# A change to a kernel

A Trainium2 kernel in raw Bass. Each change is traced through the code before it is run; then its result is given, and at the end why.

## The inputs

The reference program's inputs, by name, type and shape:

~~~text
x: float32 [32, 64, 256]
ctx_2048: float32 [32, 64, 256]
mask_1xSxS2_ff0: float32 [1, 64, 64]
L0_attn_Wq: float32 [256, 256]
L0_attn_Wk: float32 [256, 128]
L0_attn_Wv: float32 [256, 128]
L0_attn_Wo: float32 [256, 256]
L0_attn_lam_q1: float32 [8]
L0_attn_lam_k1: float32 [8]
L0_attn_lam_q2: float32 [8]
L0_attn_lam_k2: float32 [8]
L0_attn_g: float32 [16]
L0_xattn_W: float32 [64, 64]
L0_ffn_select_weight: float32 [8, 256, 8]
L0_ffn_select_mean_diff: float32 [8, 256]
L0_ffn_imp_center: float32 [8]
L0_ffn_imp_slope: float32 [8]
L0_ffn_lora_update: float32 [8, 256, 8]
L0_ffn_lora_degen: float32 [8, 256, 8]
L0_ffn_bias_w: float32 [8, 256]
L0_ffn_debias_w: float32 [8, 256]
L1_attn_A_log: float32 [32]
L1_attn_D: float32 [32]
L1_attn_B_w: float32 [64, 256]
L1_attn_B_b: float32 [64]
L1_attn_C_w: float32 [64, 256]
L1_attn_C_b: float32 [64]
L1_attn_dt_w: float32 [32, 256]
L1_attn_dt_b: float32 [32]
L1_attn_out_w: float32 [256, 256]
L1_attn_out_b: float32 [256]
L1_xattn_Wq: float32 [256, 2048]
L1_xattn_bq: float32 [2048]
L1_xattn_Wk: float32 [256, 512]
L1_xattn_bk: float32 [512]
L1_xattn_Wv: float32 [256, 512]
L1_xattn_bv: float32 [512]
L1_xattn_Wo: float32 [2048, 256]
L1_xattn_qn_w: float32 [128]
L1_xattn_kn_w: float32 [128]
L1_ffn_Wg: float32 [8, 256, 256]
L1_ffn_Wu: float32 [8, 256, 256]
L1_ffn_Wd: float32 [8, 256, 256]
L1_ffn_Ga: float32 [2, 256, 64]
L1_ffn_Gb: float32 [2, 64, 256]
L1_ffn_Ua: float32 [2, 256, 64]
L1_ffn_Ub: float32 [2, 64, 256]
L1_ffn_Da: float32 [2, 256, 64]
L1_ffn_Db: float32 [2, 64, 256]
L1_ffn_Wr: float32 [256, 8]
L1_ffn_temperature: float32 [1]
~~~

## The kernel

This version passes the check below. Parts that the changes do not touch are left out, as marked.

~~~python
import math
from contextlib import ExitStack
import numpy as np
import concourse.bass as bass
from concourse import mybir
F32 = mybir.dt.float32
F32R = mybir.dt.float32r
BF16 = mybir.dt.bfloat16
ALU = mybir.AluOpType
ACT = mybir.ActivationFunctionType
AX = mybir.AxisListType
P = 128
BATCH, SEQ, E = 32, 64, 256
TILES = BATCH * SEQ // P
# ... lines 15 to 20 left out
class Core:
    def __init__(self, nc, ctx, dram):
        self.nc, self.ctx, self.dram = nc, ctx, dram
        self.psum = ctx.enter_context(nc.psum_tensor("psum", [P, 8, 512], F32))
        self.x = self.sb("x", [P, TILES, E])
        self.row_stats = self.sb("row_stats", [P, TILES, 6])
        self.ident = self.sb("ident", [P, P])
        self.semaphores = []
    def sb(self, name, shape, dtype=F32):
        return self.ctx.enter_context(self.nc.sbuf_tensor(name, shape, dtype))
    def sem(self, name):
        self.semaphores.append(self.nc.alloc_semaphore(name=name))
        return self.semaphores[-1]
    def end_sublayer(self):
        self.nc.clear_and_free_semaphores(self.semaphores)
        self.nc.all_engine_barrier()
        self.semaphores = []
    def sems(self, name, count):
# ... lines 39 to 44 stand in the diff
        sb = lambda name, shape: scope.enter_context(nc.sbuf_tensor(f"{stage}_{name}", shape, F32))
        self.core, self.count = core, count
        self.sum2, self.half = sb("sum2", [P, count]), sb("half", [P, count])
        self.spread, self.mean = sb("spread", [P, count]), sb("mean", [P, count])
        self.var, self.log_var = sb("var", [P, count]), sb("log_var", [P, count])
        self.rstd = sb("rstd", [P, count])
        self.eps = sb("ln_eps", [P, 1])
        self.moments = core.sem(f"{stage}_ln_moments")
        self.var_ready = core.sem(f"{stage}_ln_var")
        self.log_ready = core.sem(f"{stage}_ln_log")
        self.ready = core.sem(f"{stage}_ln_ready")
    def on_vector(self, dve):
        nc, stats = self.core.nc, self.core.row_stats[:, 0:self.count]
        nc.vector.memset(self.eps[:], LN_EPS)
        nc.vector.tensor_tensor(self.sum2[:], stats[:, :, 1], stats[:, :, 4], ALU.add).then_inc(self.moments, 1)
# ... lines 60 to 72 left out
    def normalise(self, out, t):
        return self.core.nc.vector.tensor_scalar(
            out, self.core.x[:, t, :], self.mean[:, bass.ts(t, 1)], self.rstd[:, bass.ts(t, 1)],
            ALU.subtract, ALU.mult)
class FirstRows:
    PARTS = 4
    def __init__(self, core):
        self.core = core
        self.x_loaded = core.sems("x_loaded", self.PARTS)
        self.ident_loaded = core.sem("ident_loaded")
        self.stats_done = core.sem("first_stats_done")
# ... lines 84 to 86 left out
    def on_sync(self, sp):
        core = self.core
        for g, tiles in enumerate(self.groups()):
            sp.dma_start(core.x[:, tiles, :], core.dram["x"].rearrange("(t p) e -> p t e", p=P)[:, tiles, :]).then_inc(self.x_loaded[g], 16)
        sp.dma_start(core.ident[:], core.dram["ident"]).then_inc(self.ident_loaded, 16)
    def on_vector(self, dve):
        core = self.core
        for g, tiles in enumerate(self.groups()):
            dve.wait_ge(self.x_loaded[g], 16)
            for t in range(tiles.start, tiles.stop):
                core.nc.vector.bn_stats(core.row_stats[:, t, :], core.x[:, t, :]).then_inc(self.stats_done, 1)
        dve.wait_ge(self.stats_done, TILES)
C_HEADS, C_HD = 8, 8
HALF_HEADS = C_HEADS // 2
PARTS = 3
# ... lines 102 to 106 left out
RING = 4
# ... lines 108 to 111 left out
class FeatureStacks:
# ... lines 113 to 119 left out
    def store(self, sp, name, tile, term, part):
        to = self.dram[name].rearrange("(a d) g f -> a g d f", d=C_HD)[term, bass.ts(tile, 2 * C_HEADS)]
        return sp.dma_start(to, part)
# ... lines 123 to 126 left out
    def load_q(self, sp, tile, slot, done):
        of = self.dram["q_parts"][:, bass.ts(tile, 2 * C_HEADS), :].rearrange("p (b l h) f -> p b l (h f)", b=2, l=LANES)
        for lane in range(LANES):
            first = LANE * lane
            for a in range(PARTS):
                count = (PARTS - a) * C_HD
                sp.dma_start(self.q_stack[first:first + count, slot].rearrange("p b h f -> p b (h f)"), of[0:count, :, lane]).then_inc(done, 16)
                first += count
# ... lines 135 to 140 left out
def differential_attention(core, stacks):
    nc, dram, ps, ident = core.nc, core.dram, core.psum, core.ident
    with ExitStack() as scope:
        sb = lambda name, shape, dt=F32: scope.enter_context(nc.sbuf_tensor(f"da_{name}", shape, dt))
        sem = lambda name: core.sem(f"da_{name}")
        first_rows, ln = FirstRows(core), RowNorm(core, "da", scope)
# ... lines 147 to 184 left out
        rms_logs, rms_ready, scaled_ready, attnT_psum, attnT_ready, out_psum, x_ready, stats_done = (
            sem(n) for n in ("rms_logs", "rms_ready", "scaled_ready", "attnT_psum", "attnT_ready", "out_psum", "x_ready", "stats_done"))
# ... lines 187 to 205 left out
        def started(t, first):
            return not isinstance(t, int) or t >= first
# ... lines 208 to 210 left out
        def _(sp):
# ... lines 212 to 217 left out
            for g in range(0, TILES, RING):
                rows = dram["ctx"].rearrange("(t p) e -> p t e", p=P)[:, g:g + RING, :]
                sp.dma_start(context[:, g:g + RING], rows).then_inc(context_loaded, 16)
            for lane in range(LANES):
                sp.dma_start(stacks.k_stack[LANE * lane + MAX_ROW:LANE * lane + STACK_ROWS].rearrange("p r b h f -> p (r b h f)"), dram["fa_ones"]).then_inc(ones_loaded, 16)
            def store_keys(n):
                sp.wait_ge(k_split, n + 1)
                for term, a in enumerate(K_TERMS):
                    stacks.store(sp, "k_parts", n, term, k_parts[:, n, a]).then_inc(k_stored, 16)
# ... lines 227 to 229 left out
            for n in range(RING):
                sp.wait_ge(q_split, n + 1)
                for a in range(PARTS):
                    stacks.store(sp, "q_parts", n, a, stacks.parts[:, n, a]).then_inc(q_stored, 16)
# ... lines 234 to 247 left out
        def _(pool):
# ... lines 249 to 272 left out
            def turn(t, valid):
                if valid(t):
# ... lines 275 to 280 left out
                    for half in range(2):
                        rows = slice(64 * half, 64 * half + 64)
                        done = nc.gpsimd.tensor_copy(values[rows, :, :, half * 17:half * 17 + D_DV],
                                                     kept[rows, t].rearrange("p b (h d) -> p b h d", d=D_DV))
# ... lines 285 to 301 left out
        def _(act):
            act.preload_act_table_set(EXP_LN)
            ln.on_scalar(act)
            def turn(t, valid):
# ... lines 306 to 321 left out
                def exponentials(r):
                    act.wait_ge(shifted[r], t + 2)
                    nc.scalar.activation(probs[:, r], probs[:, r], ACT.Exp).then_inc(exp_done[r], 1)
# ... lines 325 to 332 left out
                if valid(t + 1):
                    exponentials(0)
# ... lines 335 to 344 left out
                if valid(t + 1):
                    exponentials(1)
# ... lines 347 to 358 left out
        def _(dve):
            first_rows.on_vector(dve)
            ln.on_vector(dve)
            nc.vector.memset(rms_eps[:], RMS_EPS)
            dve.wait_ge(ln.ready, 1)
            dve.sem_inc(x_ready, 1)
            by_head = lambda a: a.rearrange("p (h d) -> p h d", d=D_DV)
            scores = [ps[:, 2 + 2 * r:4 + 2 * r, :].rearrange("p b (h s) -> p (b h) s", s=SEQ) for r in range(2)]
            heads = ps[:, 6:8, :].rearrange("p r (g c) -> p r g c", c=64)
            sums = [heads[:, r, :, 0:34].rearrange("p g (h d) -> p g h d", d=17)[:, :, :, D_DV] for r in range(2)]
            weighted = [heads[:, r, :, 0:34].rearrange("p g (h d) -> p g h d", d=17)[:, :, :, 0:D_DV] for r in range(2)]
# ... lines 370 to 384 left out
            def turn(t, valid):
# ... lines 386 to 397 left out
                if at(t, NORM_TURN + 1):
# ... lines 399 to 401 left out
                    for n in range(RING):
                        first_ln.normalise(q_rows[:, n], n).then_inc(q_rows_ready, 1)
                if valid(t + 3):
                    if started(t, -2):
                        dve.wait_ge(xT_psum, t + 3)
                    ln.normalise(xn[:], t + 3).then_inc(xn_ready, 1)
# ... lines 408 to 444 left out
                if valid(t - 1):
                    dve.wait_ge(out_psum, t)
                    nc.vector.tensor_tensor(core.x[:, t - 1, :], core.x[:, t - 1, :], ps[:, 2, E:2 * E], ALU.add).then_inc(x_ready, 1)
                    dve.wait_ge(x_ready, t + 1)
                    nc.vector.bn_stats(core.row_stats[:, t - 1, :], core.x[:, t - 1, :]).then_inc(stats_done, 1)
                if at(t, NORM_TURN):
                    dve.wait_ge(stats_done, RING)
# ... lines 452 to 457 left out
            dve.wait_ge(stats_done, TILES)
        @block.tensor
        def _(pe):
            pe.wait_ge(first_rows.ident_loaded, 16)
            def turn(t, valid):
                def score(r):
                    banks = (2 + 2 * r, 3 + 2 * r)
                    for bank in banks:
                        nc.tensor.matmul(ps[:, bank, :], ident_bf[:], causal[:], start=True, stop=False, skip_group_check=True)
                    for b in range(2):
                        for half, bank in enumerate(banks):
                            rows = slice(64 * half, 64 * half + 64)
                            done = nc.tensor.matmul(
                                ps[64 * b:64 * b + 64, bank, :], rot[rows, r * P + 64 * b:r * P + 64 * b + 64],
                                keys[rows, :, 64 * b:64 * b + 64], start=False, stop=True, skip_group_check=True)
                    done.then_inc(scored[r], 1)
                def turn_probs(r):
                    pe.wait_ge(exp_done[r], t + 1)
                    for c in range(2):
                        if r == 1:
                            pe.wait_ge(probsT_ready[0], 2 * t + (c + 1))
                        for j in range(4):
                            done = nc.tensor.transpose(ps[:, 6 + c, j * P:(j + 1) * P], probs[:, r, (4 * c + j) * P:(4 * c + j + 1) * P], ident[:])
                        done.then_inc(probsT_psum[r], 1)
                if valid(t + 1):
# ... lines 483 to 485 left out
                    if started(t, 1):
                        pe.wait_ge(x_ready, t)
# ... lines 488 to 511 left out
                if valid(t - 1):
# ... lines 513 to 515 left out
                    else:
                        pe.wait_ge(x_ready, t)
                    for c in range(KC):
                        done = nc.tensor.transpose(ps[:, 2, c * P:(c + 1) * P], scaled[:, c * P:(c + 1) * P], ident[:])
                    done.then_inc(attnT_psum, 1)
                if valid(t + 3):
# ... lines 522 to 524 left out
                    for c in range(KC):
                        done = nc.tensor.transpose(ps[:, 3, c * P:(c + 1) * P], xn[:, c * P:(c + 1) * P], ident[:])
                    done.then_inc(xT_psum, 1)
                if valid(t):
                    for c in range(2):
                        pe.wait_ge(headsT_ready, 2 * t + (c + 1))
                        for r in range(2):
                            for g in range(2 * c, 2 * c + 2):
                                done = nc.tensor.transpose(ps[:, 6 + r, g * P:(g + 1) * P],
                                                           headsT[:].rearrange("p (g r t) -> p g r t", g=4, r=2)[:, g, r, :], ident[:])
# ... lines 535 to 559 left out
def feature_attention(core, stacks):
    nc, dram, ps, ident = core.nc, core.dram, core.psum, core.ident
    with ExitStack() as scope:
        sb = lambda name, shape, dt=F32: scope.enter_context(nc.sbuf_tensor(f"fa_{name}", shape, dt))
        sem = lambda name: core.sem(f"fa_{name}")
        ln = RowNorm(core, "fa", scope)
        ident_bf = sb("ident_bf", [P, P], BF16)
        w_out = sb("w_out", [P, P])
        rows = sb("rows", [P, E])
# ... lines 569 to 584 left out
        rows_ready, high_ready, split_step, split_done = (sem(n) for n in ("rows_ready", "high_ready", "split_step", "split_done"))
# ... lines 586 to 593 left out
        exp_below_ready, selu_parts, selu_ready, negative_ready, selu_sum, x_ready, stats_done = (
            sem(n) for n in ("exp_below_ready", "selu_parts", "selu_ready", "negative_ready", "selu_sum", "x_ready", "stats_done"))
# ... lines 596 to 608 left out
        def started(t, first):
            return not isinstance(t, int) or t >= first
        @block.sync
        def _(sp):
# ... lines 613 to 618 left out
            def max_to_stack(tile, slot, b):
                sp.wait_ge(max_rows_ready, 2 * tile + (b + 1))
                for lane in range(LANES):
                    sp.dma_start(q_stack[LANE * lane + MAX_ROW:LANE * lane + STACK_ROWS, slot, b],
                                 max_rows[PARTS * HALF_HEADS * lane:PARTS * HALF_HEADS * (lane + 1), b]).then_inc(max_stacked[b], 16)
            def load(t, slot, round):
                sp.wait_ge(scored, 8 * (t - 1))
                stacks.load_k(sp, t + 2, slot, stacked[slot])
                sp.wait_ge(stored[slot], STORES * round)
                stacks.load_q(sp, t + 2, slot, stacked[slot])
            def store(t, slot):
                sp.wait_ge(split_done, t + 1)
                for a in range(PARTS):
                    stacks.store(sp, "q_parts", t + 3, a, parts[:, slot, a]).then_inc(stored[slot], 16)
            def turn(t, ring, rounds, valid):
                if valid(t + 3):
                    if started(t, 1):
                        sp.wait_ge(values_psum, t)
# ... lines 637 to 648 stand in the diff
            nc.vector.memset(slope[:], SELU_SCALE * SELU_ALPHA).then_inc(consts_set, 1)
            def maximum(tile, b, h):
# ... lines 651 to 656 stand in the diff
                view = ps[:, 6, :].rearrange("p (g c) -> p g c", c=V_COLS)
                nc.vector.reciprocal(inv[:], view[:, :, C_HD]).then_inc(inv_ready, 1)
                dve.wait_ge(inv_ready, count)
                out = mixed[:, :, b].rearrange("p q (h d) -> p q h d", d=C_HD)
                nc.vector.tensor_tensor(out, view[:, :, 0:C_HD].rearrange("p (q h) d -> p q h d", q=2),
                                        inv[:].rearrange("p (q h) -> p q h", q=2)[:, :, :, None].to_broadcast([P, 2, C_HEADS, C_HD]),
                                        ALU.mult).then_inc(mixed_ready, 1)
            def turn(t, ring, rounds, valid):
                if isinstance(t, int) and t == 0:
# ... lines 666 to 674 stand in the diff
                            maximum(t + 1, b, 2 * g)
# ... lines 676 to 689 stand in the diff
            def values_of(tile, slot):
                act.wait_ge(values_psum, tile + 1)
                nc.scalar.copy(values[:, slot, :, :, 0:C_HD],
                               ps[:, 7, 0:E].rearrange("p (k g d) -> p k g d", k=2, d=C_HD)).then_inc(values_ready, 1)
            def max_to_rows(tile, b):
                act.wait_ge(max_turned, 2 * tile + (b + 1))
                nc.scalar.copy(max_rows[0:PARTS * C_HEADS, b], ps[0:PARTS * C_HEADS, 7, 0:E]).then_inc(max_rows_ready, 1)
            def exponentials(t, b, g):
                act.wait_ge(scored, 8 * t + (4 * b + g + 1))
                if b or started(t, 1):
                    act.wait_ge(mixed_done, 4 * t + (2 * b + g // 2 - 1))
                nc.scalar.activation(probs[:, g].rearrange("p h k q -> p h (k q)"), ps[:, 2 + 2 * (g % 2):4 + 2 * (g % 2), :], ACT.Exp).then_inc(exp_done, 1)
            def take_mixed(tile, b):
                act.wait_ge(mixed_done, 4 * tile + (2 * b + 2))
                nc.scalar.copy(mixedT[:], ps[:, 6, :].rearrange("p (k q) -> p k q", k=2)).then_inc(mixedT_ready, 1)
            def turn(t, ring, rounds, valid):
                if valid(t):
                    exponentials(t, 0, 0)
                if valid(t - 1):
                    take_mixed(t - 1, 1)
                if valid(t):
                    max_to_rows(t, 1)
                    exponentials(t, 0, 1)
                    exponentials(t, 0, 2)
                if valid(t - 1):
                    act.wait_ge(mixed_turned, t)
# ... lines 716 to 730 stand in the diff
                    act.wait_ge(selu_parts, t)
                    if started(t, 2):
                        act.wait_ge(selu_ready, t - 1)
                    nc.scalar.activation(exp_below[:], below[:], ACT.Exp, scale=-1.0).then_inc(exp_below_ready, 1)
                if valid(t):
                    exponentials(t, 1, 2)
                if valid(t + 1):
                    if isinstance(t, int) and t == -1:
                        act.wait_ge(cleared_values, 2)
                    values_of(t + 1, ring(1))
                if isinstance(t, int) and t == -1:
                    ln.on_scalar(act)
                if valid(t):
                    exponentials(t, 1, 3)
            pipeline(act, turn)
        @block.gpsimd
        def _(pool):
# ... lines 748 to 754 left out
            def split(n, slot, round):
                pool.wait_ge(rows_ready, n - 3)
                if started(n, 2 * RING):
                    pool.wait_ge(stored[slot], STORES * round - STORES)
                pool.wait_ge(split_done, n - 3)
                nc.gpsimd.tensor_tensor(parts[:, slot, 0], rows[:], zeros[:], ALU.add).then_inc(high_ready, 1)
                pool.wait_ge(high_ready, n - 3)
                nc.gpsimd.tensor_tensor(rest[:], rows[:], parts[:, slot, 0], ALU.subtract).then_inc(split_step, 1)
# ... lines 763 to 765 left out
                nc.gpsimd.tensor_tensor(parts[:, slot, 2], rest[:], parts[:, slot, 1], ALU.subtract).then_inc(split_done, 1)
            def split_max(tile, b):
                count = 2 * tile + (b + 1)
                pool.wait_ge(max_taken, 16 * tile + (8 * b + 8))
                nc.gpsimd.tensor_tensor(max_parts[:, b, :, :, 0], by_lane(neg_max[:, b]), few_zeros, ALU.add).then_inc(max_high, 1)
                pool.wait_ge(max_high, count)
                nc.gpsimd.tensor_tensor(by_lane(max_rest[:, b]), by_lane(neg_max[:, b]), max_parts[:, b, :, :, 0], ALU.subtract).then_inc(max_left, 1)
                pool.wait_ge(max_left, count)
                nc.gpsimd.tensor_tensor(max_parts[:, b, :, :, 1], by_lane(max_rest[:, b]), few_zeros, ALU.add).then_inc(max_mid, 1)
                pool.wait_ge(max_mid, count)
                nc.gpsimd.tensor_tensor(max_parts[:, b, :, :, 2], by_lane(max_rest[:, b]), max_parts[:, b, :, :, 1], ALU.subtract).then_inc(max_split, 1)
            def turn(t, ring, rounds, valid):
                if valid(t + 3) and started(t, 1):
                    split(t + 3, ring(3), rounds(3))
                if isinstance(t, int) and t == -1:
                    pool.sem_inc(split_done, 1)
# ... lines 782 to 784 left out
                if valid(t - 1):
# ... lines 786 to 790 left out
                    nc.gpsimd.tensor_tensor(selu[:], above[:], negative[:], ALU.add).then_inc(selu_sum, 1)
                    pool.wait_ge(selu_sum, t)
                    nc.gpsimd.tensor_tensor(core.x[:, t - 1, :], core.x[:, t - 1, :], selu[:], ALU.add).then_inc(x_ready, 1)
# ... lines 794 to 797 left out
        def _(pe):
# ... lines 799 to 818 left out
            def turn_mixed(tile, b):
                pe.wait_ge(mixedT_ready, 2 * tile + (b + 1))
                for q in range(2):
                    for half in range(2):
                        done = nc.tensor.transpose(ps[:, 6, (2 * q + half) * P:(2 * q + half + 1) * P],
                                                   mixedT[:, half, q * P:(q + 1) * P], ident[:])
# ... lines 825 to 831 left out
            def turn(t, ring, rounds, valid):
                def heads(b, g):
                    for r in range(LANES):
                        h, beside = 2 * g + r, 2 * g + 1 - r
                        if valid(t + 1):
                            if (b, h) == (0, 0) and started(t + 1, RING):
                                pe.wait_ge(stacked[ring(1)], LOADS * rounds(1))
                            if not isinstance(t, int) or 8 * b + h >= 2 or t + 1:
                                pe.wait_ge(max_taken, 16 * (t + 1) + (8 * b + h - 1))
                        if valid(t) and r == 0:
                            if g == 0:
                                pe.wait_ge(max_stacked[b], 16 * LANES * (t + 1))
                            if not isinstance(t, int) or 8 * t + 4 * b + g >= 2:
                                pe.wait_ge(exp_done, 8 * t + (4 * b + g - 1))
                        for half in range(2):
                            if valid(t + 1):
                                taken = largest(ring(1), b, h, half)
                            if valid(t):
                                done = score(ring(0), b, beside, half)
                        if valid(t + 1):
                            taken.then_inc(max_scored, 1)
                    if valid(t):
                        done.then_inc(scored, 1)
                heads(0, 0)
                if valid(t - 1):
                    mix(t - 1, ring(-1), 1, 1)
                if valid(t):
                    pe.wait_ge(values_ready, t + 1)
                    turn_max(t, 1)
                heads(0, 1)
                if valid(t - 1):
                    turn_mixed(t - 1, 1)
                heads(0, 2)
                if valid(t - 1):
                    if valid(t):
                        pe.wait_ge(max_rows_ready, 2 * t + 2)
                    else:
                        pe.wait_ge(channels_read, t - 1)
                    pe.wait_ge(mixed_ready, 2 * t)
                    for q in range(2):
                        done = nc.tensor.transpose(ps[:, 7, q * P:(q + 1) * P], mixed[:, q].rearrange("p b c -> p (b c)"), ident[:])
                    done.then_inc(mixed_turned, 1)
# ... lines 874 to 886 stand in the diff
                    if valid(t - 1):
                        pe.wait_ge(channels_read, t)
# ... lines 889 to 897 stand in the diff
                    for k in range(2):
                        done = nc.tensor.transpose(ps[:, 7, k * P:(k + 1) * P], context[:, ring(1), k * P:(k + 1) * P], ident[:])
                    done.then_inc(values_psum, 1)
                heads(1, 3)
                if valid(t):
                    mix(t, ring(0), 1, 0)
            pipeline(pe, turn)
F_N, F_S, F_H = 8, 8, 8
F_SEL, F_UPD = F_N * F_S, F_N * F_H
F_IN = F_SEL + F_N + F_UPD
F_MEAN, F_UPD_AT = F_SEL, F_SEL + F_N
F_MOVE = F_UPD + F_N
F_ROWS = 96
EXP_LIMIT = 87.0
# ... lines 912 to 916 left out
HALF = TILES // 2
class GroupNorm(RowNorm):
# ... lines 919 to 922 left out
    def moments_of(self, dve, g):
        nc, of = self.core.nc, slice(g * S_GROUP, (g + 1) * S_GROUP)
        stats = self.core.row_stats[:, of]
# ... lines 926 to 944 left out
def selected_state_space(core, staged, w_q_high, w_q_low):
    nc, dram, ps, ident = core.nc, core.dram, core.psum, core.ident
    with ExitStack() as scope:
        sb = lambda name, shape, dt=F32: scope.enter_context(nc.sbuf_tensor(f"fs_{name}", shape, dt))
        sem = lambda name: core.sem(f"fs_{name}")
        lnf, ln = GroupNorm(core, "fs_f", scope), GroupNorm(core, "fs_s", scope)
# ... lines 951 to 995 left out
        inputs_ready, own_ready, biased, level_ready, level_psum, outputs_ready, sums_ready, y_psum, yT_ready, out_psum, x_ready, stats_done = (
            sem(n) for n in ("inputs_ready", "own_ready", "biased", "level_ready", "level_psum", "outputs_ready", "sums_ready",
                             "y_psum", "yT_ready", "out_psum", "x_ready", "stats_done"))
# ... lines 999 to 1003 left out
        XT_BANK, F_BANK, DT_BANK, BACK_BANK, SPANS_BANK, TURNED_BANK, SCORES_BANK, SHIFT_BANK = 0, 2, 3, 4, 4, 6, 6, 7
# ... lines 1005 to 1023 left out
        def started(t, first):
            return not isinstance(t, int) or t >= first
        block = scope.enter_context(nc.Block())
        @block.sync
        def _(sp):
# ... lines 1029 to 1043 left out
        def _(pool):
# ... lines 1045 to 1093 left out
        def _(act):
# ... lines 1095 to 1120 left out
            def normalise(g):
                act.wait_ge(ln.offsets, g + 1)
                for t in tiles_of(g):
                    ln.normalise_on_scalar(xn_kept[:, t, :], t).then_inc(xn_kept_ready, 1)
# ... lines 1125 to 1138 left out
            def decays(g):
                act.wait_ge(spans_psum, g + 1)
                for k in range(2):
                    levels = slice(k * LEVELS // 2, (k + 1) * LEVELS // 2)
                    nc.scalar.activation(decay[:, of_group(g), levels].rearrange("p t m h -> p m t h"),
                                         ps[:, SPANS_BANK + k, 0:LEVELS // 2 * P].rearrange("p (m t h) -> p m t h", m=LEVELS // 2, t=S_GROUP),
# ... lines 1145 to 1167 left out
            ln.rstd_of(act, 0)
            normalise(0)
            keep_turned(3)
            ln.rstd_of(act, 1)
            act.wait_ge(weights_loaded, WEIGHT_LOADS)
            keep_xT(4)
            normalise(1)
            ln.rstd_of(act, 2)
            normalise(2)
# ... lines 1177 to 1181 left out
            ln.rstd_of(act, 3)
            keep_xT(6)
            normalise(3)
# ... lines 1185 to 1207 left out
        def _(dve):
            def rows_for_update(g):
                for t in tiles_of(g):
                    lnf.normalise(xn_kept[:, t, :], t).then_inc(xn_by_dve, 1)
# ... lines 1212 to 1281 left out
            def new_moments(g):
                for t in tiles_of(g):
                    dve.wait_ge(x_moved, t + 1)
                    nc.vector.bn_stats(core.row_stats[:, t, :], core.x[:, t, :]).then_inc(moved_stats, 1)
                dve.wait_ge(moved_stats, S_GROUP * (g + 1))
                ln.moments_of(dve, g)
            def offsets(g):
                dve.wait_ge(ln.ready, g + 1)
                ln.offset_of(of_group(g)).then_inc(ln.offsets, 1)
# ... lines 1291 to 1303 left out
            def own_terms(g):
                dve.wait_ge(scores_ready, g + 1)
                nc.vector.tensor_tensor(same[:], scoresT[:, of_group(g)], ident[:, None, :].to_broadcast([P, S_GROUP, P]), ALU.mult).then_inc(own_step, 1)
# ... lines 1307 to 1323 left out
            nc.vector.memset(ln.eps[:], LN_EPS).then_inc(ln.eps_set, 1)
            nc.vector.memset(lnf.eps[:], LN_EPS)
            stats = core.row_stats[:]
# ... lines 1327 to 1377 left out
            def turn(t, place, valid):
# ... lines 1379 to 1391 left out
                if valid(t - 1):
                    dve.wait_ge(out_psum, t)
                    dve.wait_ge(biased, TILES)
                    nc.vector.tensor_tensor(core.x[:, t - 1, :], core.x[:, t - 1, :], ps[:, 7, 0:E],
                                            ALU.add).then_inc(x_ready, 1)
                    dve.wait_ge(x_ready, t)
                    nc.vector.bn_stats(core.row_stats[:, t - 1, :], core.x[:, t - 1, :]).then_inc(stats_done, 1)
            pipeline(dve, turn, 2)
            dve.wait_ge(stats_done, TILES)
        @block.tensor
        def _(pe):
            def turn_rows(u):
# ... lines 1404 to 1410 left out
                for c in range(KC):
                    if u >= 1:
                        pe.wait_ge(xT_ready, KC * (u - 1) + c + 1)
                    for k in range(S_GROUP):
                        done = nc.tensor.transpose(ps[:, XT_BANK + c, k * P:(k + 1) * P], xn_kept[:, g * S_GROUP + k, c * P:(c + 1) * P], ident[:])
# ... lines 1416 to 1432 left out
            def turn_chosen(g):
# ... lines 1434 to 1436 left out
                for u in range(S_GROUP):
                    done = nc.tensor.transpose(ps[0:F_ROWS, TURNED_BANK, u * P:(u + 1) * P], chosen[:, g % 2, u], ident[:])
# ... lines 1439 to 1469 left out
                if g == 0:
                    pe.wait_ge(chosenT_ready, S_GROUPS)
                if g >= 1:
                    pe.wait_ge(scores_ready, g)
                for u in range(S_GROUP):
                    tokens = slice(u * P, (u + 1) * P)
                    done = nc.tensor.matmul(ps[:, SCORES_BANK, tokens], b_rows[:, g % 2, tokens], c_rows[:, g % 2, tokens], start=True, stop=True)
                done.then_inc(scored, 1)
            def span(g):
                pe.wait_ge(dA_ready, g + 1)
                if g == 0:
                    pe.wait_ge(x_moved, TILES)
                if g >= 1:
                    pe.wait_ge(decay_ready, 2 * g)
                for m in range(LEVELS):
# ... lines 1485 to 1490 stand in the diff
            shift_rows()
            project_update(0)
            project_update(1)
            turn_rows(2)
            project_update(2)
            turn_rows(3)
            project_update(3)
            turn_chosen(0)
            back_rows(0)
            turn_chosen(1)
            back_rows(1)
            turn_chosen(2)
            back_rows(2)
            turn_rows(4)
# ... lines 1505 to 1523 left out
            def turn(t, place, valid):
# ... lines 1525 to 1538 left out
                if valid(t - 1):
                    pe.wait_ge(yT_ready, t)
                    if started(t, 2):
                        pe.wait_ge(x_ready, t - 1)
# ... lines 1543 to 1546 left out
                if valid(t):
# ... lines 1548 to 1551 left out
                    for c in range(KC):
                        columns = slice(c * P, (c + 1) * P)
                        y = ps[:, 6, columns]
                        nc.tensor.matmul(y, own_rows[:, place(0), columns], ident[:], start=True, stop=False)
                        for m in range(LEVELS // 2):
                            done = nc.tensor.matmul(y, sums[:, place(0), m, columns], ident[:], start=False, stop=(m == LEVELS // 2 - 1))
# ... lines 1558 to 1562 left out
G_CHUNK = Q_COLS // G_KV
# ... lines 1564 to 1567 left out
def grouped_attention(core, raw, w_q_high, w_q_low):
    nc, dram, ps, ident = core.nc, core.dram, core.psum, core.ident
    with ExitStack() as scope:
        sb = lambda name, shape, dt=F32: scope.enter_context(nc.sbuf_tensor(f"ga_{name}", shape, dt))
        sem = lambda name: core.sem(f"ga_{name}")
        ln = RowNorm(core, "ga", scope)
# ... lines 1574 to 1608 left out
        probsT_psum, probsT_highs, probsT_lows, mixed_psum, mixed_highs, mixed_lows, out_psum, x_ready, stats_done = (
            sem(n) for n in ("probsT_psum", "probsT_highs", "probsT_lows", "mixed_psum", "mixed_highs", "mixed_lows", "out_psum", "x_ready", "stats_done"))
        LOADS = 5 * 16
        HALF = G_HEADS // 2
        W_O_PIECES = G_HEADS // 2
        def mixed_of(j):
            bank = 6 if j < 2 else 4
            return ps[:, bank:bank + 2, (j % 2) * E:(j % 2 + 1) * E]
# ... lines 1617 to 1628 left out
        def started(t, first):
            return not isinstance(t, int) or t >= first
        @block.sync
        def _(sp):
# ... lines 1633 to 1650 left out
        def _(pool):
            def w_o_lows(first, last):
                for piece in range(first, last):
                    heads = slice(2 * piece, 2 * piece + 2)
                    nc.gpsimd.tensor_tensor(w_o_low[:, heads], raw[:].rearrange("p (h e) -> p h e", e=E)[:, heads],
                                            w_o_high[:, heads].bitcast(F32), ALU.subtract).then_inc(w_o_split, 1)
# ... lines 1657 to 1659 left out
            def turn(t, valid):
                def scale_queries(half):
                    heads = slice(HALF * half, HALF * (half + 1))
                    columns = slice(HALF * G_HD * half, HALF * G_HD * (half + 1))
                    pool.wait_ge(q_invs, 2 * t + (half + 3))
                    nc.gpsimd.tensor_tensor(q_scaled[:, columns].rearrange("p (h d) -> p h d", d=G_HD), q[:, columns].rearrange("p (h d) -> p h d", d=G_HD),
                                            q_inv[:, heads, None].to_broadcast([P, HALF, G_HD]), ALU.mult).then_inc(q_scaled_ready, 1)
# ... lines 1667 to 1691 left out
        def _(act):
            ln.on_scalar(act)
# ... lines 1694 to 1696 left out
            def query_rms(n, half):
                heads = slice(HALF * half, HALF * (half + 1))
                act.wait_ge(q_sums, 2 * n + (half + 1))
                nc.scalar.activation(q_log[:, heads], q_sum[:, heads], ACT.Ln, bias=rms_eps[:], scale=1.0 / G_HD).then_inc(q_logs, 1)
                act.wait_ge(q_logs, 2 * n + (half + 1))
                nc.scalar.activation(q_inv[:, heads], q_log[:, heads], ACT.Exp, scale=-0.5).then_inc(q_invs, 1)
# ... lines 1703 to 1782 left out
        def _(dve):
            ln.on_vector(dve)
            nc.vector.memset(rms_eps[:], RMS_EPS).then_inc(consts_set, 1)
            dve.wait_ge(ln.ready, 1)
            dve.sem_inc(x_ready, 1)
# ... lines 1788 to 1808 left out
            def mask_scores(t, bank):
                dve.wait_ge(turned, t + 1)
                nc.vector.tensor_tensor(probs[:], ps[:, bank:bank + 2, :].rearrange("p k (h s) -> p (k h) s", s=SEQ),
# ... lines 1812 to 1819 left out
            def turn(t, valid):
                if isinstance(t, int) and t == LAST:
                    mask_scores(t, 0)
                if valid(t + 2):
                    ln.normalise(xn[:], t + 2).then_inc(xn_ready, 1)
# ... lines 1825 to 1862 left out
                if valid(t - 1):
                    dve.wait_ge(out_psum, t)
                    nc.vector.tensor_tensor(core.x[:, t - 1, :], core.x[:, t - 1, :], ps[:, 6, 0:E], ALU.add).then_inc(x_ready, 1)
# ... lines 1866 to 1875 left out
                if valid(t - 1):
                    dve.wait_ge(x_ready, t + 1)
                    nc.vector.bn_stats(core.row_stats[:, t - 1, :], core.x[:, t - 1, :]).then_inc(stats_done, 1)
            pipeline(dve, turn)
            dve.wait_ge(stats_done, TILES)
        @block.tensor
        def _(pe):
            def query(n, g):
                if g >= 2:
                    pe.wait_ge(q_ready, 4 * n + (g - 1))
                for c in range(KC):
                    rows, columns = slice(c * P, (c + 1) * P), slice(g * G_CHUNK, (g + 1) * G_CHUNK)
                    done = three_passes(nc, ps[:, g % 2, :], (xT_high[:, rows], xT_low[:, rows]), (w_q_high[:, c, columns], w_q_low[:, c, columns]),
                                        start=(c == 0), stop=(c == KC - 1))
                done.then_inc(q_psum, 1)
            def mix(n, pair):
                bank = 4 if pair else 6
                for j in (2 * pair, 2 * pair + 1):
                    of, columns, at = slice(j * G_HD, (j + 1) * G_HD), slice(j * E, (j + 1) * E), slice((j % 2) * E, (j % 2 + 1) * E)
                    for k, (value, prob) in enumerate(((values_high, probsT_high), (values_low, probsT_high), (values_high, probsT_low))):
                        for b in range(2):
                            half = slice(SEQ * b, SEQ * b + SEQ)
                            done = nc.tensor.matmul(ps[:, bank + b, at], value[half, of], prob[half, columns], start=(k == 0), stop=(k == 2))
                done.then_inc(mixed_psum, 1)
            def key_or_value(bank, high, low, psum_ready):
                for c in range(KC):
                    done = three_passes(nc, ps[:, bank, :], (ctxT_high[:, c], ctxT_low[:, c]), (high[:, c], low[:, c]),
# ... lines 1903 to 1908 stand in the diff
                    pe.wait_ge(q_ready, 4 * n + (g + 3))
                pe.wait_ge(q_scaled_ready, 2 * n + (g // 2 + 1))
                for h in range(4 * g, 4 * g + 4):
                    done = nc.tensor.transpose(ps[:, g % 2, (h % 4) * P:(h % 4 + 1) * P], q_scaled[:, h * G_HD:(h + 1) * G_HD], ident[:])
                done.then_inc(qT_psum, 1)
            def turn_scores(bank):
                for j in range(G_HEADS // 2):
                    done = nc.tensor.transpose(ps[:, bank + j // 4, (j % 4) * P:(j % 4 + 1) * P], scoresT[:, j * P:(j + 1) * P], ident[:])
                done.then_inc(turned, 1)
            def turn(t, valid):
                if valid(t):
                    pe.wait_ge(kT_ready, t + 1)
                    if started(t, 1):
                        pe.wait_ge(x_ready, t)
                    if valid(t + 1):
# ... lines 1924 to 1938 left out
                if valid(t - 1):
# ... lines 1940 to 1943 left out
                    else:
                        pe.wait_ge(x_ready, t)
# ... lines 1946 to 1978 left out
                if valid(t + 1):
# ... lines 1980 to 1985 left out
                    for j in range(G_KV):
                        done = nc.tensor.transpose(ps[:, 2, j * P:(j + 1) * P], k_raw[:, j * P:(j + 1) * P], ident[:])
                    done.then_inc(kT_psum, 1)
                if valid(t + 2):
                    pe.wait_ge(xn_ready, t + 3)
                    for c in range(KC):
                        done = nc.tensor.transpose(ps[:, 7, c * P:(c + 1) * P], xn[:, c * P:(c + 1) * P], ident[:])
                    done.then_inc(xT_psum, 1)
                if valid(t + 1):
                    turn_queries(t + 1, 0)
                    turn_queries(t + 1, 1)
                if valid(t):
                    pe.wait_ge(probs_ready, t + 1)
                    if started(t, 1):
                        pe.wait_ge(mixed_lows, 4 * t)
                    for j in range(G_HEADS // 2):
                        done = nc.tensor.transpose(ps[:, 4 + j // 4, (j % 4) * P:(j % 4 + 1) * P],
                                                   probs[:, 2 * j:2 * j + 2].rearrange("p b s -> p (b s)"), ident[:])
                    done.then_inc(probsT_psum, 1)
# ... lines 2005 to 2010 stand in the diff
FT = M_FF // P
ZONE_CENTER, ZONE_LOW, ZONE_HIGH = 1.0 / math.e, 0.5 - math.log(4.0 / 3.0), 0.5
ZONE_WIDTH, FALLBACK_WIDTH, TINY = 0.1, 0.3, 1e-8
M_ORDER = (2, 3, 4, 5, 6, 7, 0, 1)
def mixture(core):
    nc, dram, ps, ident = core.nc, core.dram, core.psum, core.ident
    with ExitStack() as scope:
        sb = lambda name, shape, dt=F32: scope.enter_context(nc.sbuf_tensor(f"mo_{name}", shape, dt))
        sem = lambda name: core.sem(f"mo_{name}")
        ln = RowNorm(core, "mo", scope)
        RAW, RING, LAG, MATRICES = 2, 2, 2, 3
        GATE, UP, DOWN = range(MATRICES)
        STEPS = M_EXPERTS * PAIRS
        BEHIND = MATRICES * M_LORA
# ... lines 2025 to 2060 left out
        def _(sp):
# ... lines 2062 to 2076 left out
            rows = dram["out"].rearrange("(t p) e -> p t e", p=P)
            for p in range(PAIRS):
                sp.wait_ge(added, adds_until(STEPS - PAIRS + p))
                sp.dma_start(rows[:, 2 * p:2 * p + 2, :], core.x[:, 2 * p:2 * p + 2, :]).then_inc(stored, 16)
            sp.wait_ge(stored, 16 * PAIRS)
        @block.gpsimd
        def _(pool):
# ... lines 2084 to 2105 left out
        def _(act):
            ln.on_scalar(act)
# ... lines 2108 to 2174 left out
        def _(dve):
            across = lambda a: a[:, :, None].to_broadcast([P, TILES, M_EXPERTS])
            every = lambda a: a[:, None, :].to_broadcast([P, TILES, M_EXPERTS])
            def normalise(p):
                if p >= 4:
                    dve.wait_ge(xT_psum, p - 3)
                for u in range(2):
                    ln.normalise(xn[:, p % 4, u], 2 * p + u).then_inc(xn_ready, 1)
# ... lines 2183 to 2299 left out
            ln.on_vector(dve)
            dve.wait_ge(ln.ready, 1)
            normalise(0)
# ... lines 2303 to 2307 left out
            normalise(1)
            first_low(DOWN)
            normalise(2)
            normalise(3)
            x_high(1)
            for s in range(STEPS):
# ... lines 2314 to 2323 left out
                if s < 2:
                    normalise(2 * s + 4)
                    normalise(2 * s + 5)
# ... lines 2327 to 2332 left out
        def _(pe):
            def turn_x(p):
# ... lines 2335 to 2338 left out
                for u in range(2):
                    for c in range(KC):
                        done = nc.tensor.transpose(ps[:, TURN_BANK + p % 2, c * 2 * P + u * P:c * 2 * P + (u + 1) * P],
                                                   xn[:, p % 4, u, c * P:(c + 1) * P], ident[:])
# ... lines 2343 to 2387 left out
            def narrow(s):
# ... lines 2389 to 2391 left out
                        pe.wait_ge(first_lows, MATRICES)
                    else:
                        pe.wait_ge(w_lows, MATRICES * e)
                pe.wait_ge(mid_lows, FT * (s + 1))
                if 1 <= s <= PAIRS:
                    pe.wait_ge(held_ready, s)
                if s == PAIRS + 1:
                    pe.wait_ge(logits_ready, 1)
                if s == PAIRS + 2:
                    pe.wait_ge(fold_kept, BEHIND)
                if s >= PAIRS + 4:
                    pe.wait_ge(added, adds_until(s - 4))
                for u in range(2):
                    for f in range(FT):
                        tokens = slice(u * P, (u + 1) * P)
# ... lines 2407 to 2413 stand in the diff
                    turn_x(1)
                if s == 0:
                    route_x(0)
                    route_x(1)
                if 1 <= s < 4:
                    route_x(2 * s)
                    route_x(2 * s + 1)
                if s < 3:
                    turn_x(2 * s + 2)
                    turn_x(2 * s + 3)
                if 4 <= s < 7:
                    fold(2 * (s - 4))
                    fold(2 * (s - 4) + 1)
                if s >= LAG:
                    narrow(s - LAG)
            for s in range(STEPS - LAG, STEPS):
                narrow(s)
def decoder(nc, dram):
    with ExitStack() as ctx:
        for name, count in (("q_parts", PARTS), ("k_parts", TERMS)):
            dram[name] = nc.dram_tensor(name, (count * C_HD, BATCH * C_HEADS, E), BF16, kind="Internal").ap()
        core = Core(nc, ctx, dram)
# ... lines 2436 to 2454 left out
def swapped(w):
    rows = w.shape[0]
    return w.reshape(rows, -1, 2, D_HD // 2)[:, :, ::-1].reshape(rows, -1)
def layout(inputs):
# ... lines 2459 to 2463 left out
    rows = np.arange(P)
    tri = np.where(np.arange(SEQ)[None, :] <= np.arange(SEQ)[:, None], 0.0, MASKED).astype(f32)
    out = {
        "x": a["x"].reshape(BATCH * SEQ, E),
        "ctx": a["ctx_2048"].reshape(BATCH * SEQ, E),
        "ident": np.eye(P, dtype=f32),
# ... lines 2470 to 2475 left out
        "da_head_mask": (rows[:, None] // D_HD % (D_HEADS // 2) == np.arange(D_HEADS // 2)[None, :]).astype(f32),
# ... lines 2477 to 2498 left out
    row, col = rows[:, None], rows[None, :]
# ... lines 2500 to 2521 left out
def kernel(**inputs):
# ... lines 2523 to 2526 left out
    dram = {n: nc.dram_tensor(f"in_{n}", v.shape, mybir.dt.from_np(v.dtype), kind="ExternalInput").ap() for n, v in arrays.items()}
    dram["out"] = nc.dram_tensor("out", (BATCH * SEQ, E), F32, kind="ExternalOutput").ap()
# ... lines 2529 to 2531 left out
~~~

## The check

Each version is built for the chip and then run in the instruction-level simulator with its race detector on. The run must end, and the outputs must be finite and agree with the reference within bounds. A version can fail by a data race, a semaphore race, a deadlock, NaN or inf, wrong values, a read of memory that it has not written, or a refusal by the build. The simulator fills memory that was never written with NaN and refuses most reads of bytes that still belong to an earlier tile. The race detector takes semaphore waits and drains, with what follows from them, as order. Queue order serves between TensorE's matmuls and transposes, except in the row-tile case below; on another engine it does not order a compute instruction's write after an earlier compute instruction's read, whatever the distance. It also counts as data races, when nothing orders them, two engines on one PSUM bank and 32-partition quadrant, reads included; two matmuls from different row tiles of one tiling mode into one bank and quadrant; and two Pool instructions in which different Q7 cores both read or both write the same 16 partitions, the cores being counted from each operand's start partition. A wait on an engine's compute instruction covers its earlier compute instructions. Most reads of SBUF or PSUM bytes last written under another tensor's name are refused, padding included.

## Change 1, to the kernel above

~~~diff
--- before.py
+++ after.py
@@ -39,6 +39,9 @@
         return [self.sem(f"{name}{j}") for j in range(count)]
 def chunked(weight):
     return weight.rearrange("(c p) o -> p c o", p=P)
+def keep_clock(core, bank, count):
+    for _ in range(count):
+        core.nc.tensor.matmul(core.psum[:, bank, 0:P], core.ident[:], core.ident[:], start=True, stop=True)
 class RowNorm:
     def __init__(self, core, stage, scope, count=TILES):
         nc = core.nc
@@ -637,12 +640,12 @@
                     load_context(t + 3, ring(3))
                 if valid(t):
                     max_to_stack(t, ring(0), 1)
+                if valid(t + 3) and started(t, 1):
+                    store(t, ring(3))
+                if valid(t + 1):
+                    max_to_stack(t + 1, ring(1), 0)
                 if valid(t + 2) and started(t, 2):
                     load(t, ring(2), rounds(2))
-                if valid(t + 1):
-                    max_to_stack(t + 1, ring(1), 0)
-                if valid(t + 3) and started(t, 1):
-                    store(t, ring(3))
             pipeline(sp, turn)
         @block.vector
         def _(dve):
@@ -651,6 +654,9 @@
                 dve.wait_ge(max_scored, 16 * tile + (8 * b + h + 1))
                 nc.vector.tensor_reduce(neg_max[:, b, :, head_at(h)], ps[:, h % 2, :].rearrange("p (q k) -> p q k", q=2),
                                         AX.X, ALU.max, negate=True).then_inc(max_taken, 1)
+            def row_stats(tile):
+                dve.wait_ge(x_ready, tile + 1)
+                nc.vector.bn_stats(core.row_stats[:, tile, :], core.x[:, tile, :]).then_inc(stats_done, 1)
             def divide(tile, b):
                 count = 2 * tile + (b + 1)
                 dve.wait_ge(mixed_rows, count)
@@ -666,9 +672,6 @@
                     dve.wait_ge(ln.ready, 1)
                     nc.vector.tensor_scalar(ln.rstd[:], ln.rstd[:], C_HD ** -0.5, None, ALU.mult).then_inc(scaled_rstd, 1)
                     dve.wait_ge(scaled_rstd, 1)
-                if valid(t + 3) and started(t, 1):
-                    dve.wait_ge(split_done, t)
-                    ln.normalise(rows[:], t + 3).then_inc(rows_ready, 1)
                 for b in range(2):
                     for g in range(4):
                         if valid(t + 1):
@@ -676,14 +679,17 @@
                             maximum(t + 1, b, 2 * g + 1)
                         if isinstance(t, int) and t == -1 and (b, g) == (1, 1):
                             ln.on_vector(dve)
+                        if g == 0 and b == 0 and valid(t + 3) and started(t, 1):
+                            dve.wait_ge(split_done, t)
+                            ln.normalise(rows[:], t + 3).then_inc(rows_ready, 1)
                         if g == 1 and b == 0 and valid(t - 1):
                             divide(t - 1, 1)
-                        if g == 1 and b == 1 and valid(t):
+                        if g == 2 and b == 0 and valid(t - 2):
+                            row_stats(t - 2)
+                        if g == 2 and b == 1 and valid(t):
                             divide(t, 0)
-                if valid(t - 1):
-                    dve.wait_ge(x_ready, t)
-                    nc.vector.bn_stats(core.row_stats[:, t - 1, :], core.x[:, t - 1, :]).then_inc(stats_done, 1)
             pipeline(dve, turn)
+            row_stats(TILES - 1)
             dve.wait_ge(stats_done, TILES)
         @block.scalar
         def _(act):
@@ -716,15 +722,17 @@
                     nc.scalar.copy(mixed_c[:], ps[:, 7, 0:E]).then_inc(mixed_c_ready, 1)
                 if valid(t):
                     exponentials(t, 0, 3)
+                if valid(t):
+                    exponentials(t, 1, 0)
                 if valid(t - 1):
                     act.wait_ge(projected, t)
+                    if started(t, 2):
+                        act.wait_ge(selu_sum, t - 1)
                     nc.scalar.activation(below[:], ps[:, 7, E:2 * E], ACT.Relu, scale=-1.0).then_inc(selu_parts, 1)
                     nc.scalar.activation(above[:], ps[:, 7, E:2 * E], ACT.Relu, scale=SELU_SCALE).then_inc(channels_read, 1)
                 if valid(t):
-                    exponentials(t, 1, 0)
+                    exponentials(t, 1, 1)
                     take_mixed(t, 0)
-                if valid(t):
-                    exponentials(t, 1, 1)
                 if valid(t + 1):
                     max_to_rows(t + 1, 0)
                 if valid(t - 1):
@@ -874,13 +882,13 @@
                 heads(0, 3)
                 if valid(t):
                     mix(t, ring(0), 0, 0)
+                heads(1, 0)
                 if valid(t - 1):
                     pe.wait_ge(mixed_c_ready, t)
                     nc.tensor.matmul(ps[:, 7, E:2 * E], w_out[:], mixed_c[:], start=True, stop=True).then_inc(projected, 1)
-                heads(1, 0)
+                heads(1, 1)
                 if valid(t):
                     mix(t, ring(0), 0, 1)
-                heads(1, 1)
                 if valid(t + 1):
                     if isinstance(t, int) and t == -1:
                         pe.wait_ge(loaded, 32)
@@ -889,9 +897,9 @@
                     elif valid(t):
                         pe.wait_ge(max_rows_ready, 2 * t + 2)
                     turn_max(t + 1, 0)
+                heads(1, 2)
                 if valid(t):
                     turn_mixed(t, 0)
-                heads(1, 2)
                 if valid(t + 1):
                     pe.wait_ge(context_ready[ring(1)], 16 * rounds(1) + 16)
                     pe.wait_ge(max_rows_ready, 2 * t + 3)
@@ -1485,6 +1493,7 @@
                     k, at = SPANS_BANK + m // (LEVELS // 2), m % (LEVELS // 2)
                     done = nc.tensor.matmul(ps[:, k, at * P:(at + 1) * P], spans[:, m], dA[:, of_group(g)].rearrange("p t h -> p (t h)"), start=True, stop=True)
                 done.then_inc(spans_psum, 1)
+            keep_clock(core, SPANS_BANK, 6)
             turn_rows(0)
             turn_rows(1)
             pe.wait_ge(f_loaded, F_LOADS)
@@ -1903,6 +1912,8 @@
                                         start=(c == 0), stop=(c == KC - 1))
                 done.then_inc(psum_ready, 1)
             def turn_queries(n, g):
+                if isinstance(n, int) and n < 2 and g == 0:
+                    keep_clock(core, 4, 11 + 3 * n)
                 if g >= 2:
                     pe.wait_ge(qT_ready, 4 * n + (g - 1))
                 else:
@@ -2005,6 +2016,7 @@
                 if valid(t + 1):
                     turn_queries(t + 1, 2)
                     turn_queries(t + 1, 3)
+            keep_clock(core, 4, 5)
             pipeline(pe, turn)
 M_EXPERTS, M_FF = 8, 256
 M_RANK, M_LORA = 64, 2
@@ -2407,7 +2419,9 @@
                         done = three_passes(nc, ps[:, down_bank(s), u * E:(u + 1) * E], (mid_high[:, s % 4, f, tokens], mid_low[:, s % 4, f, tokens]),
                                             (w_high[:, e % RING, DOWN, f], w_low[:, e % RING, DOWN, f]), start=(f == 0), stop=(f == FT - 1))
                 done.then_inc(down_psum, 1)
+            keep_clock(core, 2, 5)
             turn_x(0)
+            keep_clock(core, 2, 4)
             for s in range(STEPS):
                 widen(s)
                 if s == 0:
~~~

### Trace

1. Hunks in order.
 - `keep_clock(core, bank, count)`: F32 matmuls of `core.ident` by itself into columns 0:128 of a bank, with no wait and no increment.
 - SP in feature_attention: `store(t)` and `max_to_stack(t+1,0)` now precede `load(t)`.
 - DVE: new `row_stats(tile)`. `normalise` moves after the (0,0) maxima, `divide(t,0)` from (1,1) to (1,2), and the bn_stats of tile t-1 becomes tile t-2 at (0,2), with tile 15 after the pipeline.
 - ACT: `exponentials(t,1,0)` goes before the Relu pair, which gains a `selu_sum` wait; `take_mixed(t,0)` follows `exponentials(t,1,1)`.
 - PE: the projection follows `heads(1,0)`, `mix(t,0,1)` follows `heads(1,1)`, and `turn_mixed(t,0)` follows `heads(1,2)`.
 - keep_clock calls: SPANS_BANK (4) in the state space, bank 4 in grouped attention, bank 2 in the mixture.

2. SP: can `load` now come too late, or block something? At t=5, `store(5)` waits `split_done` 6, which Pool's `split(8)` gives. That needs `rows_ready` 5, and DVE raises it after the maxima of tile 6, heads 0 and 1. PE produces those in `heads(0,0)` of turn 5, which needs tile 6 stacked (SP turn 4) and `max_stacked[0]` of tile 5 (SP turn 4). All of it is older. `max_to_stack(6,0)` waits `max_rows_ready` 13, whose inputs also need only tile 6's stack. `load(5)` brings tile 7, first wanted in PE turn 6. No cycle. `load_q` still waits `stored[slot]` for its own slot, and `store` increments slot ring(3), a different semaphore.

3. DVE `normalise` of t+3: `rows` is still read by Pool's earlier split. `dve.wait_ge(self...)` is not used here; the guard is `dve.wait_ge(split_done, t)`, and it moved together with the write. Trips t=1..12 give `rows_ready` 1..12, as Pool's `n - 3` expects. Closed.

4. `row_stats`: t=2 gives tile 0 with `x_ready` 1, t=9 gives tile 7 with 8, and t=16 gives tile 14 with 15. The call after the pipeline gives tile 15 with 16. The sum is 16 = TILES, provided the default pipeline ends at t=16, which is what the deepest `valid(t - 1)` uses need. The pipeline body is left out. A register t makes `valid` true, and `started(t, 2)` before SP's `load` already requires that phase to start at t=2 or later, so t-2 is a real tile.

5. What did the removed end-of-turn `wait_ge(x_ready, t)` order besides bn_stats? Through the DVE maxima it told PE and ACT that Pool had finished with `above`. The added `act.wait_ge(selu_sum, t - 1)` replaces this. Turn t-1's sum reads `above` and is the (t-1)th increment. At t=1 nothing earlier exists, and at t=2 the wait is for 1. `below` is read by ACT's own `exp_below` activation, and the queue does not order that against a rewrite. The sum uses `negative`, derived from that activation, so `selu_sum` carries its completion. The deriving lines 786 to 790 are left out.

6. Does Pool's `selu` rewrite still follow its own x add? At t=15 there are no maxima to carry `x_ready` 14 back before the rewrite. `selu_ready` and `negative_ready` have no producer in the printed DVE or ACT code, so Pool raises them on instructions after that add. Waiting for one covers earlier Pool instructions. The wait lines themselves are unseen, but the dependence of the sum on `negative` requires one.

7. Could the `selu_sum` wait deadlock? In ACT turn 5 it waits for Pool's turn 4 sum, which needs `exp_below_ready` 4 from ACT turn 4. DVE (0,2) in turn 5 waits `x_ready` 4, also turn 4 work. Nothing from turn 5 is needed.

8. PE against ACT, middle trip t=5.
 - `heads(1,0)` waits `exp_done` 43, exponentials (0,2). ACT (1,0) waits `scored` 45 and `mixed_done` 21, both issued on PE before the projection.
 - The projection waits `mixed_c_ready` 5, produced before (0,3).
 - ACT's Relus wait `projected` 5. PE `heads(1,1)` waits `exp_done` 44, exponentials (0,3), before the Relus.
 - ACT (1,1) waits `scored` 46; `take_mixed(5,0)` waits `mixed_done` 22, with `mix(5,0,1)` ahead of every later PE wait.
 - `turn_max(6,0)` waits `channels_read` 5 before it touches bank 7, and the Relus are already passed.
 - `heads(1,2)` waits `exp_done` 45; `turn_mixed(5,0)` waits `mixedT_ready` 11.

9. `divide(5,0)` waits `mixed_rows` 11 from `turn_mixed(5,0)`. DVE reaches it after the maxima of (1,2), heads 4 and 5, which PE scored in `heads(1,2)` just before. `heads(1,3)` asks `max_taken` 16·6+13 and 16·6+14, the counts reached by those same maxima, so it does not need heads 6 and 7. `mix(5,1,0)` follows. No cycle. The score banks keep their guards: the waits inside `heads` moved with it.

10. Bank 7 in the tail: at t=15 the `valid(t+1)` block is skipped, and in t=16 the transpose of `mixed` waits `channels_read` 15. Closed by `pe.wait_ge(channels_read, t - 1)`.

11. keep_clock legality: SBUF F32 operands, PSUM output of 128 columns, inside one bank, full 128 rows, so no differing row tiles. `ident` is loaded under its own name and waited for by PE in the first sublayer. Each `start=True` clears written-bits of the entire bank (the Trainium skill's PSUM page), so any open group in the bank would matter, as would live data in columns 0:128 or another engine's access.

12. State space: bank 4 is written before `turn_rows(0)`. Its other printed users (BACK, SPANS) get their data from later PE writes, and the prior sublayer ended with `all_engine_barrier`. Safe on the printed lines.

13. Grouped attention: the first call precedes all work. In turn -1, `turn_queries(0,0)` writes bank 4 before any probsT or mix. In turn 0, `turn_queries(1,0)` writes it 14 times, before `probsT` of tile 0 and before any mix, since `mix` needs tile -1. The remaining suspicion is `mask_scores(0, bank)`, whose usual bank is on left-out lines. If it were 4, these matmuls would race the DVE read unless a wait on the left-out lines orders them. The printed banks suggest otherwise: the score phase waits `x_ready`, which frees bank 6, and the following tile t-1 block has `else: x_ready`, which again points at 6 and 7. The probsT write waits `mixed_lows` for banks 4 and 5. Not proved.

14. Mixture: bank 2 is written before and after `turn_x(0)`. That would matter only if TURN_BANK were 2; its definition is left out. Nothing else of the stage has run on PE, so another engine reading bank 2 needs an earlier PE result there. Open only through that constant.

15. Weighing: the reordered attention stage closes on waits and counts, and the removed `x_ready` wait has its replacement. The riskiest new access is the turn 0 keep_clock into bank 4, with the mixture's bank 2 after it. Neither shows a fault in the printed lines. The riskiest visible rewrite, `above` and `below`, is closed by `act.wait_ge(selu_sum, t - 1)`. The forecast is a pass, with a bank race as the main alternative.

Verdict before the run: it passes the check (chance of passing: 74 in 100).

### Result

The version passed the check. It also gave the right result on a Trainium2 chip.

## Why change 1 passed

A near version failed with a data race:

~~~text
RaceCondition: Single-core race (core 0)
WRITE(fa_above) without proper synchronization with prior op READ(fa_above) which is Pool instruction #354, but this WRITE is only synchronized with Pool instructions through #351.
Prior Instruction I-4909 :  PL TensorTensor wait:S[fa_negative_ready]>=15 out=[dt.float32@fa_selu_set:[[256, 128], [1, 256]]] in=[dt.float32@fa_above_set:[[256, 128], [1, 256]], dt.float32@fa_negative_set:[[256, 128], [1, 256]]] op=AluOpType.add  update:S[fa_selu_sum]++1
[cut]
~~~

From that version to this one:

~~~diff
--- before.py
+++ after.py
@@ -727,4 +727,6 @@
                 if valid(t - 1):
                     act.wait_ge(projected, t)
+                    if started(t, 2):
+                        act.wait_ge(selu_sum, t - 1)
                     nc.scalar.activation(below[:], ps[:, 7, E:2 * E], ACT.Relu, scale=-1.0).then_inc(selu_parts, 1)
                     nc.scalar.activation(above[:], ps[:, 7, E:2 * E], ACT.Relu, scale=SELU_SCALE).then_inc(channels_read, 1)
~~~

The weak place is ACT's rewrite of `above` in the tail turn 16. It may run only after Pool's sum for tile 14 has read `above`.

In the passing kernel, DVE ended turn 15 with `dve.wait_ge(x_ready, t)` at 15. `divide(15, 1)` followed, and its `mixed_ready` led through `mixed_turned` and `mixed_c_ready` to `projected` 16, which ACT awaits. The change moves that wait into `row_stats(t - 2)`. In turn 16 this comes at (0,2), after `divide(15, 1)` at (0,1). The last `x_ready` count carried along the chain is then 14, from `row_stats(13)`.

`act.wait_ge(selu_sum, t - 1)` restores the order: at t=16 it waits for 15, the tile 14 sum.

Without it, the near version's message names that sum, Pool #354, waiting `fa_negative_ready` for 15 and updating `fa_selu_sum`. The write to `fa_above` was ordered only through #351, three Pool instructions earlier; the printed lines do not show which instruction that is.

The rule comes from the message: the write needs synchronisation with the earlier read on another engine. The Trainium skill's overview also calls unsynchronised concurrent access to one memory a real hazard.

The trace in hindsight. The forecast was right. Step 5 decided it: it tied the removed `x_ready` wait to `above` and closed it with `selu_sum`. It named only "the DVE maxima" as the carrier. Turns 15 and 16 have no maxima, and `divide(t - 1, 1)` carried the order there. Steps 5 and 6 leaned on left-out Pool lines, step 4 on the unseen `pipeline` body, step 12 partly on unseen bank users. Steps 13 and 14 left the mask bank and `TURN_BANK` open; the pass shows no conflict in the simulator, and the chip result was right.

To carry over. When a wait is moved later in a software pipeline, check in the tail turns, where the usual carriers are skipped, which other engine's buffer rewrite relied on its old place, and that a wait that covers the last reader, directly or through a chain, replaces it.
